# A change to a kernel

A Trainium2 kernel in raw Bass. Each change is traced through the code before it is run; then its result is given, and at the end why.

## The inputs

The reference program's inputs, by name, type and shape:

~~~text
x: float32 [8, 112, 256]
ctx_768: float32 [8, 375, 192]
L0_attn_W_in: float32 [256, 1160]
L0_attn_W_out: float32 [512, 256]
L0_attn_dt_bias: float32 [8]
L0_attn_A_log: float32 [8]
L0_attn_D_skip: float32 [8]
L0_attn_norm_weight: float32 [512]
L0_xattn_Wq: float32 [256, 1024]
L0_xattn_Wk: float32 [192, 1024]
L0_xattn_Wv: float32 [192, 1024]
L0_xattn_Wo: float32 [1024, 256]
L0_xattn_bo: float32 [256]
L0_ffn_Wg: float32 [256, 8]
L0_ffn_W1: float32 [8, 256, 512]
L0_ffn_W2: float32 [8, 512, 256]
L1_attn_wq: float32 [256, 64]
L1_attn_bq: float32 [64]
L1_attn_wqc: float32 [64, 128]
L1_attn_bqc: float32 [128]
L1_attn_wqr: float32 [256, 128]
L1_attn_bqr: float32 [128]
L1_attn_wkv: float32 [256, 64]
L1_attn_bkv: float32 [64]
L1_attn_wkr: float32 [256, 128]
L1_attn_bkr: float32 [128]
L1_attn_wkc: float32 [64, 128]
L1_attn_bkc: float32 [128]
L1_attn_wv: float32 [64, 256]
L1_attn_bv: float32 [256]
L1_attn_wo: float32 [256, 256]
L1_attn_bo: float32 [256]
L1_xattn_Wq: float32 [256, 1024]
L1_xattn_Wk: float32 [192, 1024]
L1_xattn_Wv: float32 [192, 1024]
L1_xattn_Wo: float32 [1024, 256]
L1_xattn_bo: float32 [256]
L1_ffn_base_w: float32 [256, 256]
L1_ffn_base_b: float32 [256]
L1_ffn_lora_A: float32 [256, 8]
L1_ffn_lora_B: float32 [8, 8, 256]
L1_ffn_router_w: float32 [8, 256]
L1_ffn_router_b: float32 [8]
~~~

## The kernel

This version passes the check below. Parts that the changes do not touch are left out, as marked.

~~~python
from contextlib import ExitStack
import numpy as np
import concourse.bass as bass
from concourse import mybir
F32 = mybir.dt.float32
F32R = mybir.dt.float32r
BF16 = mybir.dt.bfloat16
ALU = mybir.AluOpType
ACT = mybir.ActivationFunctionType
AX_X = mybir.AxisListType.X
EXP_LN = "natural_log_exp_and_others"
B, T, D = 8, 112, 256
# ... lines 13 to 15 left out
ST, SP_ = 3, S // 3
# ... lines 17 to 24 left out
INNER = 1024
E0, F0, FM = 8, 512, 4
H1, HD1, R1 = 16, 16, 128
# ... lines 28 to 30 left out
C_ID = 0
# ... lines 32 to 44 left out
def constants():
# ... lines 46 to 56 left out
    inv = 1.0 / np.float32(10000.0) ** (np.arange(PAIRS, dtype=np.float32) / np.float32(PAIRS))
    c[:, C_FREQ:C_FREQ + PAIRS] = inv.astype(np.float64) / (2 * np.pi)
    c[:, C_HEAD:C_HEAD + 8] = (np.arange(128) // HD1)[:, None] == np.arange(8)[None, :]
# ... lines 60 to 64 left out
    last = None
    for k, (lhs, rhs) in enumerate(pairs):
        last = pe.matmul(out, lhs, rhs, start=(k == 0), stop=(k == len(pairs) - 1))
# ... lines 68 to 73 left out
def wait_past(eng, sem, value):
    if not isinstance(value, int) or value > 0:
        eng.wait_ge(sem, value)
class Chain:
    def __init__(self, eng, sem, links):
        self.eng, self.sem, self.links, self.item, self.done = eng, sem, links, 0, links
# ... lines 80 to 84 left out
    def link(self, ins):
        self.done += 1
        ins.then_inc(self.sem, 1)
        self.eng.wait_ge(self.sem, self.item * self.links + self.done)
def skewed(eng, front, back):
# ... lines 90 to 92 left out
    with eng.Fori(0, B // 2 - 1) as j:
        front(2 * j + 2, 0)
        back(2 * j + 1, 1)
# ... lines 96 to 108 stand in the diff
class Core:
    def __init__(self, nc, ctx):
        self.nc = nc
        self.phase_sems = []
        sb = lambda name, shape: ctx.enter_context(nc.sbuf_tensor(name, shape, F32))
# ... lines 114 to 117 left out
        self.bank = [ctx.enter_context(nc.psum_tensor(f"bank{k}", [128, 512], F32)) for k in range(8)]
        self.loaded = ctx.enter_context(nc.semaphore("const_loaded"))
        self.wq, self.wk, self.wv = sb("wq", [128, KD, INNER]), sb("wk", [128, 2, INNER]), sb("wv", [128, 2, INNER])
        self.wo, self.bo = sb("wo", [128, INNER // 128, D]), sb("bo", [T, D])
        self.xw_loaded = ctx.enter_context(nc.semaphore("cross_weights_loaded"))
# ... lines 123 to 129 left out
    def allocate_parts(self, ctx):
        sb = lambda name, shape: ctx.enter_context(self.nc.sbuf_tensor(name, shape, F32))
# ... lines 132 to 136 left out
        self.w_high, self.w_low, self.w_rest, self.w_rest_low = (
            {n: sbr(f"w{n}_{part}", [128, INNER]) for n in "kv"} for part in ("high", "low", "rest", "rest_low"))
    def sem(self, name):
        self.phase_sems.append(self.nc.alloc_semaphore(name=name))
        return self.phase_sems[-1]
# ... lines 142 to 145 left out
    def load_cross_weights(self, sp, d, layer):
        name = f"L{layer}_xattn_W"
        sp.dma_start(self.wk[:, :, :], d[name + "k"].rearrange("(c p) n -> p c n", p=128)).then_inc(self.xw_loaded, 16)
        sp.dma_start(self.wv[:, :, :], d[name + "v"].rearrange("(c p) n -> p c n", p=128)).then_inc(self.xw_loaded, 16)
        sp.dma_start(self.wq[:, :, :], d[name + "q"].rearrange("(c p) n -> p c n", p=128)).then_inc(self.xw_loaded, 16)
        sp.dma_start(self.wo[:, :, :], d[name + "o"].rearrange("(c p) n -> p c n", p=128)).then_inc(self.xw_loaded, 16)
        sp.dma_start(self.bo[:, :], d[f"L{layer}_bo"].broadcast_to([T, D])).then_inc(self.xw_loaded, 16)
# ... lines 153 to 174 left out
def project_time_and_gate(core, d, zs, dt, dta, cosine, sine):
    nc = core.nc
    bank = core.bank
    with ExitStack() as ctx:
        sb = lambda name, shape: ctx.enter_context(nc.sbuf_tensor(name, shape, F32))
# ... lines 180 to 194 left out
        with nc.Block() as block:
# ... lines 196 to 229 left out
            def _(dve):
# ... lines 231 to 251 left out
                chain.link(dve.tensor_scalar(whole[:, :, :], turns[:, :, :], ROUND, ROUND, ALU.add, ALU.subtract))
                chain.link(dve.tensor_tensor(sin_in[:, :, :], turns[:, :, :], whole[:, :, :], ALU.subtract))
                dve.tensor_scalar(cos_in[:, :, :], sin_in[:, :, :], 0.25, None, ALU.add)
                chain.link(dve.tensor_scalar(whole[:, :, :], sin_in[:, :, :], 0.25, 0.5, ALU.add, ALU.is_gt))
                dve.tensor_tensor(cos_in[:, :, :], cos_in[:, :, :], whole[:, :, :], ALU.subtract).then_inc(angles_ready, 1)
# ... lines 257 to 273 left out
def state_space(core, d, zs, dt, dta, cosine, sine):
    nc = core.nc
    bank = core.bank
    with ExitStack() as ctx:
        sb = lambda name, shape: ctx.enter_context(nc.sbuf_tensor(name, shape, F32))
# ... lines 279 to 294 left out
        sem = lambda name: core.sem("ss_" + name)
# ... lines 296 to 304 left out
        rounded = sem("rounded")
        front_chain, middle_chain, end_chain, act_chain = sem("dve_front"), sem("dve_middle"), sem("dve_end"), sem("act")
        with nc.Block() as block:
# ... lines 308 to 319 left out
            def _(pe):
                ident = core.c(128, C_ID, 128)
# ... lines 322 to 336 left out
                def turn(i, p):
# ... lines 338 to 341 left out
                    for g in range(2):
                        for m in range(4):
                            last = pe.transpose(bank[5 + g][:, m * T:(m + 1) * T],
                                                rot[p][:, g, 2 * m:2 * m + 2, :].rearrange("t h n -> t (h n)"), ident[0:T, 0:T])
# ... lines 346 to 361 left out
                def turn_y(i):
                    pe.wait_ge(y2_ready, i + 1)
                    for m in range(4):
                        last = pe.transpose(bank[7][:, m * T:(m + 1) * T], y2[:, m * 128:(m + 1) * 128], ident[0:T, 0:T])
# ... lines 366 to 373 left out
                def turn_state(i):
                    pe.wait_ge(normed_ready, i + 1)
                    for c in range(KD):
                        last = pe.transpose(bank[6][:, c * T:(c + 1) * T], normed[:, c * 128:(c + 1) * 128], ident[0:T, 0:T])
                    last.then_inc(nt_ready, 1)
                def round_(i, p, front, middle, end):
                    if middle:
# ... lines 381 to 385 left out
                    if middle:
# ... lines 387 to 389 left out
                    if end:
                        out_projection(i - 1, not middle)
                    if middle:
# ... lines 393 to 395 left out
                overlapped(pe, round_)
            @block.vector
            def _(dve):
# ... lines 399 to 404 left out
                def rotate(i, p):
# ... lines 406 to 417 left out
                    dve.tensor_tensor(rot[p][:, :, :, 1:2 * PAIRS:2], prod[2][:, :, :, :], prod[3][:, :, :, :],
                                      ALU.subtract).then_inc(rot_ready, 1)
# ... lines 420 to 454 left out
                def normalize(i):
                    dve.wait_ge(rstd_ready, i + 1)
                    chain_e.link(dve.tensor_scalar(normed[:, :], res[:, :], mv[:, 0:1], rstd[:, :], ALU.subtract, ALU.mult))
                    dve.sem_inc(normed_ready, 1)
                    chain_e.link(dve.tensor_copy(core.x[:, i, :], normed[:, :]))
                def round_(i, p, front, middle, end):
                    if middle:
# ... lines 462 to 464 left out
                    if middle:
# ... lines 466 to 472 left out
                    if middle:
# ... lines 474 to 476 left out
                overlapped(dve, round_)
            @block.scalar
            def _(act):
# ... lines 480 to 523 left out
                def round_(i, p, front, middle, end):
                    if middle:
# ... lines 526 to 529 left out
                    if front:
                        copy_projected(i + 1, 1 - p)
                        exp_decay(i + 1, 1 - p)
# ... lines 533 to 539 stand in the diff
                    if not front:
                        return
                    n, q = i + 1, 1 - p
# ... lines 543 to 546 left out
                                       core.rows[:, R_DSKIP:R_DSKIP + H0].unsqueeze(2).broadcast_to([T, H0, P0]),
                                       ALU.mult).then_inc(skip_ready, 1)
                    pool.wait_ge(exp_done, n + 1)
# ... lines 550 to 575 stand in the diff
                overlapped(pool, round_)
                split_ahead()
def cross_attention(core, d, layer):
    nc = core.nc
    G, DH = ((16, 64), (8, 128))[layer]
    PER = 128 // DH
# ... lines 582 to 585 left out
    bank = core.bank
    RA, RB, OUT, NT = "ra", "rb", "out", "nt"
# ... lines 588 to 593 left out
    def jobs(u, heads, front, tail):
        made, count = [], [0, 0]
        for n in range(u + 1):
# ... lines 597 to 599 left out
            if tail and n == U_NT:
                now.append((1, NT, 0))
# ... lines 602 to 605 left out
            if heads and n == U_RA:
# ... lines 607 to 612 left out
    def place(u, what, heads, front, tail):
        return next(n for b, n, kind, a in jobs(u, heads, front, tail) if kind == what)
# ... lines 615 to 619 left out
    with ExitStack() as ctx:
        sb = lambda name, shape: ctx.enter_context(nc.sbuf_tensor(f"x{layer}_{name}", shape, F32))
        pair = lambda name, shape: [sb(f"{name}{p}", shape) for p in range(2)]
        ctx_t, ctx_high, ctx_low, ctx_rest, rest_high = core.ctx_t, core.ctx_high, core.ctx_low, core.ctx_rest, core.rest_high
        w_high, w_low, w_rest, w_rest_low = core.w_high, core.w_low, core.w_rest, core.w_rest_low
        kt, v, qt = pair("kt", [128, M, S]), pair("v", [SP_, ST, INNER]), pair("qt", [128, M, T])
        prob = pair("prob", [T, S])
        prob_t = [[sb(f"prob_t{p}{e}", [SP_, ST, T]) for e in range(PER)] for p in range(2)]
        negmax, total, inv = sb("negmax", [T, G]), sb("total", [T, G]), sb("inv", [T, INNER])
# ... lines 629 to 632 left out
        sem = lambda name: core.sem(f"x{layer}_{name}")
        ctx_loaded = [sem("ctx_loaded0"), sem("ctx_loaded1")]
        job_ready, job_used = [sem("job_ready0"), sem("job_ready1")], [sem("job_used0"), sem("job_used1")]
        s_ready, max_ready, p_ready, pt_ready, pt_copied, pv_done = (
            sem("s_ready"), sem("max_ready"), sem("p_ready"), sem("pt_ready"), sem("pt_copied"), sem("pv_done"))
# ... lines 638 to 644 stand in the diff
        PROB = lambda u, e: prob[e if PER == 2 else u % 2]
        def rounds(eng, round_):
            round_(-1, 1)
            round_(0, 0)
            with eng.Fori(0, B // 2 - 1) as j:
# ... lines 650 to 657 left out
        with nc.Block() as block:
            @block.sync
            def _(sp):
                for i in range(2, B):
                    wait_past(sp, split_done, i - 3)
                    sp.dma_start(ctx_t[i % 2][:, :, :], d["ctx_t"][i].rearrange("(c p) n -> p c n", p=128)).then_inc(ctx_loaded[i % 2], 16)
            @block.gpsimd
            def _(pool):
                chain = Chain(pool, split_chain, 2)
                def split(i, p):
                    chain.start(i - 2)
                    pool.wait_ge(ctx_loaded[p], 8 * i - 8 * p)
                    wait_past(pool, split_done, i - 2)
# ... lines 671 to 675 left out
                    chain.link(pool.tensor_tensor(ctx_low[p][:, :], ctx_t[p][:, 0, :], ctx_high[p][:, :].bitcast(F32), ALU.subtract))
                    pool.tensor_tensor(ctx_rest[p][CB:128, :], ctx_t[p][CB:128, 1, :], rest_high[p][CB:128, :].bitcast(F32),
                                       ALU.subtract).then_inc(split_done, 1)
# ... lines 679 to 681 left out
                def spread(i, half):
                    g = slice(half * G // 2, (half + 1) * G // 2)
                    pool.wait_ge(inv_head_ready, 2 * i + half + 1)
                    pool.wait_ge(split_done, min(i + 1, B - 2))
                    wait_past(pool, inv_ready, 2 * i + half)
                    pool.tensor_copy(inv[:, half * 512:(half + 1) * 512].rearrange("t (g e) -> t g e", e=DH),
# ... lines 688 to 697 left out
            def _(pe):
                ident = core.c(128, C_ID, 128)
                context = lambda q, cols: dict(high=ctx_high[q][:, cols], low=ctx_low[q][:, cols], rest=ctx_rest[q][:, cols],
                                               last=ctx_rest[q][:, cols])
                weights = lambda n, cols: dict(high=w_high[n][:, cols], low=w_low[n][:, cols], rest=w_rest[n][:, cols],
                                               last=w_rest_low[n][:, cols])
# ... lines 704 to 711 left out
                def turn(i, u):
                    for e in range(PER):
# ... lines 714 to 716 left out
                        for k in range(ST):
                            last = pe.transpose(T_BANK(u, e)[0:SP_, k * T:(k + 1) * T], PROB(u, e)[:, k * SP_:(k + 1) * SP_], ident[0:T, 0:T])
                        last.then_inc(pt_ready, 1)
                def weigh(i, u, p):
# ... lines 721 to 725 left out
                    for k in range(ST):
                        for e in range(PER):
                            g = u * PER + e
                            last = pe.matmul(bank[6 + u // HU][e * DH:(e + 1) * DH, at:at + T], v[p][:, k, g * DH:(g + 1) * DH],
                                             prob_t[u % 2][e][:, k, :], start=(k == 0), stop=(k == ST - 1))
                    last.then_inc(pv_done, 1)
                def job(i, p, b, n, kind, a):
                    q = 1 - p
                    heads, out = parts(i)[0], bank[b]
# ... lines 735 to 737 left out
                            last = accumulate(pe, out[:, m * T:(m + 1) * T], [
                                (core.wq[:, c, (4 * a + m) * 128:(4 * a + m + 1) * 128], core.xt[:, c, bass.ts(i + 1, T)])
                                for c in range(KD)])
                    elif kind == "k":
                        if a == 0:
                            wait_past(pe, split_done, i)
                        last = accumulate(pe, out[:, 0:SE], exact_products(
                            weights("k", slice(a * 128, (a + 1) * 128)), context(q, slice(0, SE))))
                    elif kind == "v":
                        last = accumulate(pe, out[0:SP_, :], exact_products(
                            context(q, slice(a // 2 * SP_, (a // 2 + 1) * SP_)), weights("v", slice(a % 2 * 512, (a % 2 + 1) * 512))))
                    elif kind in (RA, RB):
                        pe.wait_ge(inv_ready, 2 * i + (1 if kind == RA else 0))
                        for m in range(HU):
                            u = a * HU + m
                            last = pe.transpose(out[:, m * T:(m + 1) * T], inv[:, u * 128:(u + 1) * 128], ident[0:T, 0:T])
# ... lines 754 to 756 left out
                    else:
                        pe.wait_ge(normed_ready, i)
                        for c in range(KD):
                            last = pe.transpose(out[:, c * T:(c + 1) * T], normed[:, c * 128:(c + 1) * 128], ident[0:T, 0:T])
                    last.then_inc(job_ready[b], 1)
                def round_(i, p):
                    heads, front, tail = parts(i)
                    for u in range(U):
                        if heads:
# ... lines 766 to 774 left out
                        for b, n, kind, a in jobs(u, heads, front, tail):
                            job(i, p, b, n, kind, a)
                        if front and not heads and u == U_KEYS:
                            scores(i + 1, 0, 1 - p)
                rounds(pe, round_)
            def empty(eng, i, p, b, n, kind, a, copy):
                q, src = 1 - p, bank[b]
                eng.wait_ge(job_ready[b], before(i, b) + n + 1)
# ... lines 783 to 790 left out
                assert kind == NT
                return copy(core.xt[:, :, bass.ts(i - 1, T)], src[:, 0:2 * T].rearrange("d (c t) -> d c t", c=KD), None)
            @block.vector
            def _(dve):
                chain = Chain(dve, dve_chain, 5)
                def copy(out, in_, scale):
                    if scale is None:
                        return dve.tensor_copy(out, in_)
                    return dve.tensor_scalar(out, in_, scale, None, ALU.mult)
# ... lines 800 to 805 left out
                def copy_turned(i, u):
                    for e in range(PER):
                        dve.wait_ge(pt_ready, (i * U + u) * PER + e + 1)
                        dve.tensor_copy(prob_t[u % 2][e][:, :, :], T_BANK(u, e)[0:SP_, 0:ST * T]
                                        .rearrange("s (k t) -> s k t", k=ST)).then_inc(pt_copied, 1)
                def invert(i, half):
                    g = slice(half * G // 2, (half + 1) * G // 2)
                    dve.wait_ge(p_ready, i * G + (half + 1) * G // 2)
                    dve.reciprocal(inv_head[:, g], total[:, g]).then_inc(inv_head_ready, 1)
# ... lines 815 to 830 left out
                def normalize(i):
                    dve.wait_ge(rstd_ready, i)
                    chain.link(dve.tensor_scalar(normed[:, :], res[:, :], mv[:, 0:1], rstd[:, :], ALU.subtract, ALU.mult))
                    dve.sem_inc(normed_ready, 1)
                    chain.link(dve.tensor_copy(core.x[:, i - 1, :], normed[:, :]))
                def round_(i, p):
                    heads, front, tail = parts(i)
                    for u in range(U):
                        if tail and u == 0:
                            invert(i - 1, 1)
                        if heads:
# ... lines 842 to 848 left out
                        if tail and u == 1:
                            divide(i - 1, 1, before(i, 0) + place(0, RB, heads, front, tail) + 1)
                        if heads and u == U_RA + 1:
                            divide(i, 0, before(i, 0) + place(U_RA, RA, heads, front, tail) + 1)
                        for b, n, kind, a in jobs(u, heads, front, tail):
                            if b == 1 and kind == OUT:
                                residual(i, before(i, 1) + n)
                            elif b == 1:
                                empty(dve, i, p, b, n, kind, a, copy).then_inc(job_used[1], 1)
                        if tail and u == U_NT - 1:
# ... lines 859 to 864 stand in the diff
                chain = Chain(act, act_chain, 1)
                def copy(out, in_, scale):
                    if scale is None:
                        return act.copy(out, in_)
                    return act.activation(out, in_, ACT.Copy, scale=scale)
# ... lines 870 to 880 left out
                def round_(i, p):
                    heads, front, tail = parts(i)
                    for u in range(U):
                        if heads:
# ... lines 885 to 890 left out
                        for b, n, kind, a in jobs(u, heads, front, tail):
                            if b == 0:
                                empty(act, i, p, b, n, kind, a, copy).then_inc(job_used[0], 1)
                        if front and not heads and u == U_KEYS:
# ... lines 895 to 897 left out
def wide_cross_attention(core, d):
    nc = core.nc
    layer = 1
    G, DH = 8, 128
# ... lines 902 to 904 left out
    bank = core.bank
    QUERY, CTX_MAIN, CTX_REST, OUT, NT = "query", "ctx_main", "ctx_rest", "out", "nt"
# ... lines 907 to 910 left out
    def jobs(i, u, late):
        if u in (0, 1, 3) and not late:
            m, a = i // 2 + 1, i % 2 * 3 + (0, 1, None, 2)[u]
            return [(QUERY, m, a)] if m < B // 2 and i < B else []
        if u == 0 and late and i + 1 < B:
            return [(CTX_REST, i + 1)]
        if u == 1 and late and i + 1 < B:
# ... lines 918 to 924 stand in the diff
    for job_ in [j for i in range(B + 1) for u in range(J) for late in range(2) for j in jobs(i, u, late)]:
        number[job_] = len(number)
# ... lines 927 to 931 left out
    with ExitStack() as ctx:
        sb = lambda name, shape: ctx.enter_context(nc.sbuf_tensor(f"x{layer}_{name}", shape, F32))
# ... lines 934 to 941 left out
        negmax, total, inv = sb("negmax", [T, G]), sb("total", [T, G]), sb("inv", [T, G])
        res, normed = sb("res", [T, D]), sb("normed", [T, D])
        stats, mv, rstd, pad = sb("stats", [T, 6]), sb("mv", [T, 2]), sb("rstd", [T, 1]), sb("pad", [T, 1])
        sem = lambda name: core.sem(f"x{layer}_{name}")
# ... lines 946 to 956 left out
        with nc.Block() as block:
# ... lines 958 to 965 left out
            def _(pool):
                pool.wait_ge(core.xw_loaded, 80 * (layer + 1))
# ... lines 968 to 970 left out
            def _(pe):
                ident = core.c(128, C_ID, 128)
                def prepare(n, job_):
                    out, kind = PRE_BANK[n % 2], job_[0]
                    wait_past(pe, pre_used[n % 2], n // 2)
                    if kind == "turn":
                        _, name, c, g = job_
                        w = dict(q=core.wq, k=core.wk, v=core.wv)[name]
                        rows = 128 if name == "q" or c == 0 else CB
                        for k in range(512 // rows):
                            h = 4 * g + k
                            last = pe.transpose(out[:, k * rows:(k + 1) * rows], w[0:rows, c, h * 128:(h + 1) * 128], ident[0:rows, 0:rows])
# ... lines 983 to 1014 left out
                def work(out, job_):
# ... lines 1016 to 1021 left out
                    elif kind == CTX_MAIN:
                        for k in range(ST):
                            last = pe.transpose(out[0:SP_, k * 128:(k + 1) * 128], ctx_t[i % 2][:, 0, k * SP_:(k + 1) * SP_], ident)
                    elif kind == CTX_REST:
                        for k in range(ST):
                            last = pe.transpose(out[0:SP_, k * CB:(k + 1) * CB], ctx_t[i % 2][0:CB, 1, k * SP_:(k + 1) * SP_],
                                                ident[0:CB, 0:CB])
# ... lines 1029 to 1031 left out
                    else:
                        for c in range(KD):
                            last = pe.transpose(out[:, c * T:(c + 1) * T], normed[:, c * 128:(c + 1) * 128], ident[0:T, 0:T])
                    return last
                def job(job_):
# ... lines 1037 to 1046 left out
                    elif kind == NT:
# ... lines 1048 to 1068 left out
                def turn(i, j):
                    w = i * J + j
                    wait_past(pe, pt_copied, 2 * w)
                    for e in range(2):
                        pe.wait_ge(p_ready, 2 * w + e + 1)
                        for k in range(ST):
                            last = pe.transpose(T_BANK[e][0:SP_, k * T:(k + 1) * T], prob[w % 2][e][:, k * SP_:(k + 1) * SP_], ident[0:T, 0:T])
                        last.then_inc(pt_ready, 1)
                def weigh(i, half):
# ... lines 1078 to 1085 left out
                    cols, heads, c = slice(half * 2 * T, (half + 1) * 2 * T), slice(2 * half, 2 * half + 2), cn[i % 2]
                    turned = lambda e, k: pt[e][:, k, heads, :].rearrange("s j t -> s (j t)")
# ... lines 1088 to 1094 left out
                pe.wait_ge(core.xw_loaded, 80 * (layer + 1))
# ... lines 1096 to 1116 left out
            def empty(job_, src, copy):
                kind, i = job_[0], job_[1]
                if kind == "turn":
                    _, name, c, g = job_
                    w = dict(q=wq_t, k=wk_t, v=wv_t)[name]
# ... lines 1122 to 1138 left out
                assert kind == NT
# ... lines 1140 to 1145 left out
            def _(dve):
                chain = Chain(dve, dve_chain, 5)
                def copy(out, in_, scale):
                    if scale is None:
                        return dve.tensor_copy(out, in_)
                    return dve.tensor_scalar(out, in_, scale, None, ALU.mult)
# ... lines 1152 to 1160 left out
                def normalize_heads(i, j):
                    w = i * J + j
                    dve.wait_ge(e_ready, 2 * w + 2)
                    dve.reciprocal(inv[:, 2 * j:2 * j + 2], total[:, 2 * j:2 * j + 2]).then_inc(inv_ready, 1)
                    dve.wait_ge(inv_ready, w + 1)
                    for e in range(2):
                        g = 2 * j + e
                        dve.tensor_scalar(prob[w % 2][e][:, :], prob[w % 2][e][:, :], inv[:, g:g + 1], None, ALU.mult).then_inc(p_ready, 1)
# ... lines 1169 to 1185 left out
                def normalize(i):
                    dve.wait_ge(rstd_ready, i + 1)
                    chain.link(dve.tensor_scalar(normed[:, :], res[:, :], mv[:, 0:1], rstd[:, :], ALU.subtract, ALU.mult))
# ... lines 1189 to 1221 left out
                def copy(out, in_, scale):
                    if scale is None:
                        return act.copy(out, in_)
                    return act.activation(out, in_, ACT.Copy, scale=scale)
# ... lines 1226 to 1281 left out
def mixture(core, d):
    nc = core.nc
    bank = core.bank
    HALF = N // 2
    HI = B // 2
    with ExitStack() as ctx:
        sb = lambda name, shape: ctx.enter_context(nc.sbuf_tensor("moe_" + name, shape, F32))
# ... lines 1289 to 1299 left out
        per = {n: sb(n, [T, B]) for n in ("max", "sum", "inv", "best", "pick", "sum2", "inv2")}
        stats, mv, rstd, pad = sb("stats", [T, B, 6]), sb("mv", [T, B, 2]), sb("rstd", [T, B, 1]), sb("pad", [T, 1])
        sem = lambda name: core.sem("moe_" + name)
# ... lines 1303 to 1306 left out
        high_done, low_done, w_rounded, w_split = sem("high_done"), sem("low_done"), sem("w_rounded"), sem("w_split")
# ... lines 1308 to 1310 left out
        def rounds(eng, round_):
            round_(0, 0)
            with eng.Fori(0, E0 // 2 - 1) as j:
# ... lines 1314 to 1320 left out
        with nc.Block() as block:
            @block.sync
            def _(sp):
                sp.dma_start(wg[:, :, :], d["L0_ffn_Wg"].rearrange("(c p) n -> p c n", p=128)).then_inc(wg_loaded, 16)
                def load(e, p):
                    wait_past(sp, w_split, e - 1)
# ... lines 1327 to 1335 left out
            def _(pe):
# ... lines 1337 to 1356 left out
                def round_(e, p):
                    own, before = parts(e)
                    if own:
                        pe.wait_ge(w_split, e + 1)
# ... lines 1361 to 1373 left out
                ident = core.c(128, C_ID, 128)
                pe.wait_ge(normed_ready, 1)
                for b in range(B // 2):
                    for u in range(2):
                        for c in range(KD):
                            at = (u * KD + c) * T
                            last = pe.transpose(bank[b][:, at:at + T], core.x[:, 2 * b + u, c * 128:(c + 1) * 128], ident[0:T, 0:T])
                    last.then_inc(nt_ready, 1)
            @block.vector
            def _(dve):
# ... lines 1384 to 1393 left out
                dve.tensor_tensor(xt_low[:, :, :], core.xt[:, :, :], xt_high[:, :, :].bitcast(F32), ALU.subtract).then_inc(xt_split, 1)
                dve.wait_ge(w_rounded, 1)
                dve.tensor_tensor(w1_low[0][:, :, :], w1[0][:, :, :], w1_high[0][:, :, :].bitcast(F32), ALU.subtract)
                dve.tensor_tensor(w2_low[0][:, :, :], w2[0][:, :, :], w2_high[0][:, :, :].bitcast(F32), ALU.subtract).then_inc(w_split, 1)
                dve.wait_ge(logits_ready, 1)
                link(dve.tensor_reduce(s["max"], logits, AX_X, ALU.max))
                tt(g["shifted"], logits, wide("max"), ALU.subtract).then_inc(shifted_ready, 1)
                dve.wait_ge(e_ready, 1)
                link(dve.tensor_reduce(s["sum"], g["e"], AX_X, ALU.add))
                link(dve.reciprocal(s["inv"], s["sum"]))
                link(tt(g["prob"], g["e"], wide("inv"), ALU.mult))
# ... lines 1405 to 1417 left out
                link(dve.reciprocal(s["inv2"], s["sum2"]))
# ... lines 1419 to 1429 left out
                def low(e, half):
                    for m in range(FM):
# ... lines 1432 to 1434 left out
                        dve.tensor_tensor(h_low[half][:, m, :], sq[m % 2][:, :], h_high[half][:, m, :].bitcast(F32),
                                          ALU.subtract).then_inc(low_done, 1)
                def split_low(e, p):
                    dve.wait_ge(w_rounded, e + 1)
                    dve.tensor_tensor(w1_low[p][:, :, :], w1[p][:, :, :], w1_high[p][:, :, :].bitcast(F32), ALU.subtract)
                    dve.tensor_tensor(w2_low[p][:, :, :], w2[p][:, :, :], w2_high[p][:, :, :].bitcast(F32),
                                      ALU.subtract).then_inc(w_split, 1)
# ... lines 1442 to 1457 left out
                for i in range(B):
                    last = dve.tensor_scalar(core.x[:, i, :], core.x[:, i, :], mv[:, i, 0:1], rstd[:, i, :], ALU.subtract, ALU.mult)
# ... lines 1460 to 1523 left out
def low_rank_experts(core, d, out):
    nc = core.nc
    bank = core.bank
    W = W_LORA
    with ExitStack() as ctx:
        sb = lambda name, shape, dt=F32: ctx.enter_context(nc.sbuf_tensor("lora_" + name, shape, dt))
# ... lines 1530 to 1533 left out
        top, total, inv = sb("top", [T, B]), sb("total", [T, B]), sb("inv", [T, B])
        gm, gm_t = sb("gm", [T, B, E1, RK]), sb("gm_t", [E1 * RK, B, T])
        stats, mv, rstd, pad = sb("stats", [T, B, 6]), sb("mv", [T, B, 2]), sb("rstd", [T, B, 1]), sb("pad", [T, 1])
        sem = lambda name: core.sem("lora_" + name)
# ... lines 1538 to 1542 left out
        with nc.Block() as block:
# ... lines 1544 to 1550 left out
            def _(pe):
                ident = core.c(128, C_ID, 128)
# ... lines 1553 to 1558 left out
                for i in range(B):
                    last = pe.transpose(bank[i // 4][0:E1 * RK, i % 4 * T:(i % 4 + 1) * T],
                                        gm[:, i, :, :].rearrange("t e r -> t (e r)"), ident[0:T, 0:T])
# ... lines 1562 to 1571 left out
            def _(dve):
# ... lines 1573 to 1581 left out
                dve.tensor_tensor(shifted[:, :, :], logits, wide(top), ALU.subtract).then_inc(shifted_ready, 1)
# ... lines 1583 to 1587 left out
                chain.link(dve.reciprocal(inv[:, :], total[:, :]))
                chain.link(dve.tensor_tensor(gate[:, :, :], e[:, :, :], wide(inv), ALU.mult))
# ... lines 1590 to 1603 left out
                for i in range(B):
                    dve.tensor_scalar(core.x[:, i, :], core.x[:, i, :], mv[:, i, 0:1], rstd[:, i, :], ALU.subtract,
# ... lines 1606 to 1614 left out
                chain.link(act.activation(rstd[:, :, :], mv[:, :, 1:2], ACT.Ln))
                act.activation(rstd[:, :, :], rstd[:, :, :], ACT.Exp, scale=-0.5).then_inc(rstd_ready, 1)
def latent_attention(core, d):
# ... lines 1618 to 1624 stand in the diff
        sbw = lambda name, shape: whole.enter_context(nc.sbuf_tensor("la_" + name, shape, F32))
        lat = sbw("lat", [128, N])
        qg, kg = sbw("qg", [128, KD, N]), sbw("kg", [128, KD, N])
        wv, wo, rows = core.la_wv, core.la_wo, core.la_rows
        sem = lambda name: core.sem("la_" + name)
# ... lines 1630 to 1692 left out
        with ExitStack() as ctx:
# ... lines 1694 to 1696 left out
            v = pair("v", [T, H1, AUG])
            masked = pair("masked", [T, GB, T])
            prob = pair("prob", [T, GB, T])
# ... lines 1700 to 1710 stand in the diff
            mask_chain, divide_chain, end_chain, act_chain = sem("dve_mask"), sem("dve_divide"), sem("dve_end"), sem("act")
            with nc.Block() as block:
                @block.gpsimd
                def _(pool):
                    def round_(n, parity, front, middle, end):
# ... lines 1716 to 1718 left out
                        wait_past(pool, s_ready, NG * (i - 1))
                        for c in range(KD):
                            pool.tensor_tensor(k_sep[p][:, c, :, :], kg[:, c, bass.ts(i, T)].unsqueeze(1).broadcast_to([128, 8, T]),
                                               core.c(128, C_HEAD, 8).unsqueeze(2).broadcast_to([128, 8, T]), ALU.mult)
                        wait_past(pool, v_ready, i - 1)
# ... lines 1724 to 1730 stand in the diff
                def _(pe):
                    ident = core.c(128, C_ID, 128)
                    def scores(i, p, j):
                        if j == 0:
                            pe.wait_ge(sep_ready, i + 1)
                        wait_past(pe, s_used, NG * (i - 1) + j + 1 if not isinstance(i, int) or i else 0)
                        heads = slice(j % 2 * GB, (j % 2 + 1) * GB)
                        pe.matmul(bank[j][0:T, 0:GB * T], q[p][:, j // 2, :],
                                  k_sep[p][:, j // 2, heads, :].rearrange("d h t -> d (h t)"), start=True, stop=True).then_inc(s_ready, 1)
                    def values(i, p):
                        wait_past(pe, nt_copied, i - 1)
                        pe.matmul(bank[4][0:T, 0:D], lat_i[p][:, :], wv[:, :], start=True, stop=True).then_inc(v_ready, 1)
                    def turn(i, j):
                        pe.wait_ge(e_done, NG * i + j + 1)
                        wait_past(pe, et_copied, NG * i + j - 1)
                        for hh in range(GB):
                            last = pe.transpose(bank[5 + j % 2][0:T, hh * T:(hh + 1) * T], prob[j % 2][:, hh, :], ident[0:T, 0:T])
                        last.then_inc(et_ready, 1)
                    def weigh(i, p, j):
                        pe.wait_ge(et_copied, NG * i + j + 1)
                        if j == 0:
                            pe.wait_ge(v_copied, i + 1)
# ... lines 1753 to 1762 stand in the diff
                        wait_past(pe, nt_copied, i)
                        for c in range(KD):
                            last = pe.transpose(bank[4][:, c * T:(c + 1) * T], o[:, c * 128:(c + 1) * 128], ident[0:T, 0:T])
# ... lines 1766 to 1769 left out
                    def turn_state(i):
                        pe.wait_ge(normed_ready, i + 1)
                        for c in range(KD):
                            last = pe.transpose(bank[4][:, c * T:(c + 1) * T], normed[:, c * 128:(c + 1) * 128], ident[0:T, 0:T])
                        last.then_inc(nt_ready, 1)
                    def round_(i, p, front, middle, end):
                        for j in range(NG):
                            if middle:
                                turn(i, j)
                            if end and j == 0:
                                turn_output(i - 1, not middle)
                            if middle and j > 0:
# ... lines 1782 to 1784 left out
                            if end and j == 2:
                                out_projection(i - 1)
                        if middle:
# ... lines 1788 to 1793 stand in the diff
                            values(i + 1, 1 - p)
                    pe.wait_ge(wo_loaded, 48)
                    overlapped(pe, round_)
                @block.vector
                def _(dve):
                    chain_m, chain_d, chain_e = Chain(dve, mask_chain, 2 * NG), Chain(dve, divide_chain, 1), Chain(dve, end_chain, 5)
                    def add_bias(i, p):
                        dve.wait_ge(v_ready, i + 1)
                        wait_past(dve, o_ready, i - 1)
                        dve.tensor_tensor(v[p][:, :, 0:HD1], bank[4][0:T, 0:D].rearrange("t (h e) -> t h e", h=H1),
                                          rows[:, 0, :].rearrange("t (h e) -> t h e", h=H1), ALU.add).then_inc(v_copied, 1)
                    def mask(i, j):
                        chain_m.resume(i, 2 * j)
                        dve.wait_ge(s_ready, NG * i + j + 1)
                        m = masked[j % 2]
                        t = top[:, GB * j:GB * (j + 1)]
                        wait_past(dve, e_done, NG * i + j - 1)
                        chain_m.link(dve.tensor_tensor(m[:, :, :], bank[j][0:T, 0:GB * T].rearrange("t (h s) -> t h s", h=GB),
                                                       core.c(T, C_CAUSAL, T).unsqueeze(1).broadcast_to([T, GB, T]), ALU.add))
                        dve.sem_inc(s_used, 1)
                        chain_m.link(dve.tensor_reduce(t, m[:, :, :], AX_X, ALU.max))
# ... lines 1815 to 1824 stand in the diff
                    def residual(i):
                        chain_e.start(i)
                        chain_e.link(dve.tensor_tensor(res[:, :], core.x[:, i, :], rows[:, 1, :], ALU.add))
# ... lines 1828 to 1833 left out
                    def normalize(i):
                        dve.wait_ge(rstd_ready, i + 1)
                        chain_e.link(dve.tensor_scalar(normed[:, :], res[:, :], mv[:, 0:1], rstd[:, :], ALU.subtract, ALU.mult))
                        dve.sem_inc(normed_ready, 1)
                        dve.tensor_copy(core.x[:, i, :], normed[:, :])
                    def round_(i, p, front, middle, end):
                        if middle:
# ... lines 1841 to 1847 left out
                        if middle:
# ... lines 1849 to 1855 left out
                    overlapped(dve, round_)
                @block.scalar
                def _(act):
                    chain = Chain(act, act_chain, 1)
                    act.preload_act_table_set(EXP_LN)
                    def exps(i, j):
                        act.wait_ge(masked_ready, NG * i + j + 1)
                        wait_past(act, et_ready, NG * i + j - 1)
                        act.activation(prob[j % 2][:, :, :], masked[j % 2][:, :, :], ACT.Exp, scale=HD1 ** -0.5).then_inc(e_done, 1)
# ... lines 1865 to 1870 stand in the diff
                        act.copy(ot[:, :, :], bank[4][:, 0:KD * T].rearrange("d (c t) -> d c t", c=KD)).then_inc(ot_copied, 1)
                    def deviation(i):
                        chain.start(i)
# ... lines 1874 to 1879 left out
                    def round_(i, p, front, middle, end):
                        for j in range(NG):
                            if middle and j > 0:
                                exps(i, j)
                            if end and j == 0:
                                copy_output(i - 1)
                            if middle and j > 0:
# ... lines 1887 to 1892 stand in the diff
                            deviation(i - 1)
                            copy_state(i - 1)
                    overlapped(act, round_)
def build(nc, d, out):
    with ExitStack() as ctx:
        core = Core(nc, ctx)
# ... lines 1899 to 1962 left out
~~~

## The check

Each version is built for the chip and then run in the instruction-level simulator with its race detector on. The run must end, and the outputs must be finite and agree with the reference within bounds. A version can fail by a data race, a semaphore race, a deadlock, NaN or inf, wrong values, a read of memory that it has not written, or a refusal by the build. The simulator fills memory that was never written with NaN and refuses most reads of bytes that still belong to an earlier tile. The race detector takes semaphore waits and drains, with what follows from them, as order. Queue order serves between TensorE's matmuls and transposes, except in the row-tile case below; on another engine it does not order a compute instruction's write after an earlier compute instruction's read, whatever the distance. It also counts as data races, when nothing orders them, two engines on one PSUM bank and 32-partition quadrant, reads included; two matmuls from different row tiles of one tiling mode into one bank and quadrant; and two Pool instructions in which different Q7 cores both read or both write the same 16 partitions, the cores being counted from each operand's start partition. A wait on an engine's compute instruction covers its earlier compute instructions. Most reads of SBUF or PSUM bytes last written under another tensor's name are refused, padding included.

## Change 1, to the kernel above

~~~diff
--- before.py
+++ after.py
@@ -96,13 +96,15 @@
         front(2 * j + 3, 1)
         back(2 * j + 2, 0)
     back(B - 1, 1)
-def overlapped(eng, round_):
+def overlapped(eng, round_, ahead_of_last=None):
     round_(-1, 1, True, False, False)
     round_(0, 0, True, True, False)
     with eng.Fori(0, B // 2 - 1) as j:
         round_(2 * j + 1, 1, True, True, True)
         round_(2 * j + 2, 0, True, True, True)
     round_(B - 1, 1, False, True, True)
+    if ahead_of_last:
+        ahead_of_last()
     round_(B, 0, False, False, True)
 def nothing(item, p):
     pass
@@ -533,7 +535,12 @@
                     if end:
                         deviation(i - 1)
                         copy_state(i - 1)
-                overlapped(act, round_)
+                def round_weights():
+                    act.wait_ge(core.xw_loaded, 80)
+                    for n, w in (("k", core.wk), ("v", core.wv)):
+                        act.copy(core.w_high[n][:, :], w[:, 0, :])
+                        act.copy(core.w_rest[n][:, :], w[:, 1, :])
+                overlapped(act, round_, round_weights)
             @block.gpsimd
             def _(pool):
                 def round_(i, p, front, middle, end):
@@ -550,26 +557,17 @@
                     pool.tensor_tensor(decay[q][:, :, :], decay[q][:, :, :],
                                        core.c(T, C_TRI, T).unsqueeze(1).broadcast_to([T, H0, T]), ALU.mult).then_inc(decay_ready, 1)
                 def split_ahead():
-                    w = dict(k=core.wk, v=core.wv)
-                    pool.wait_ge(core.xw_loaded, 80)
-                    for n in "kv":
-                        pool.tensor_copy(core.w_high[n][:, :], w[n][:, 0, :])
-                        last = pool.tensor_copy(core.w_rest[n][:, :], w[n][:, 1, :])
-                    last.then_inc(rounded, 1)
                     pool.wait_ge(core.ctx_first, 32)
                     for p in range(2):
                         pool.tensor_copy(core.ctx_high[p][:, :], core.ctx_t[p][:, 0, :])
                         pool.tensor_copy(core.rest_high[p][:, :], core.ctx_t[p][:, 1, :])
                         last = pool.tensor_copy(core.ctx_rest[p][0:CB, :], core.ctx_t[p][0:CB, 1, :])
                     last.then_inc(rounded, 1)
-                    pool.wait_ge(rounded, 2)
-                    for n in "kv":
-                        pool.tensor_tensor(core.w_low[n][:, :], w[n][:, 0, :], core.w_high[n][:, :].bitcast(F32), ALU.subtract)
-                        pool.tensor_tensor(core.w_rest_low[n][:, :], w[n][:, 1, :], core.w_rest[n][:, :].bitcast(F32), ALU.subtract)
+                    pool.wait_ge(rounded, 1)
                     for p in range(2):
                         last = pool.tensor_tensor(core.ctx_low[p][:, :], core.ctx_t[p][:, 0, :], core.ctx_high[p][:, :].bitcast(F32), ALU.subtract)
                     last.then_inc(rounded, 1)
-                    pool.wait_ge(rounded, 3)
+                    pool.wait_ge(rounded, 2)
                     for p in range(2):
                         pool.tensor_tensor(core.ctx_rest[p][CB:128, :], core.ctx_t[p][CB:128, 1, :],
                                            core.rest_high[p][CB:128, :].bitcast(F32), ALU.subtract)
@@ -638,7 +636,7 @@
         inv_head_ready, inv_ready, ot_ready = sem("inv_head_ready"), sem("inv_ready"), sem("ot_ready")
         var_ready, rstd_ready, normed_ready = sem("var_ready"), sem("rstd_ready"), sem("normed_ready")
         dve_chain, act_chain = sem("dve"), sem("act")
-        split_chain, split_done = sem("split_chain"), sem("split_done")
+        split_chain, split_done, w_split = sem("split_chain"), sem("split_done"), sem("w_split")
         bias_added = sem("bias_added")
         S_BANK = lambda u, e: bank[2 + (e if PER == 2 else u % 2)]
         T_BANK = lambda u, e: bank[4 + (e if PER == 2 else u % 2)]
@@ -859,6 +857,10 @@
                             normalize(i)
                         if front and not heads and u == U_KEYS:
                             row_max(i + 1, 0)
+                for name, w in (("k", core.wk), ("v", core.wv)):
+                    dve.tensor_tensor(w_low[name][:, :], w[:, 0, :], w_high[name][:, :].bitcast(F32), ALU.subtract)
+                    dve.tensor_tensor(w_rest_low[name][:, :], w[:, 1, :], w_rest[name][:, :].bitcast(F32),
+                                      ALU.subtract).then_inc(w_split, 1)
                 rounds(dve, round_)
             @block.scalar
             def _(act):
@@ -918,7 +920,9 @@
             return [(CTX_MAIN, i + 1)]
         if u == 2 and late and i > 0:
             return [(OUT, i - 1)]
-        if u == 3 and late and i > 0:
+        if u == 2 and not late and i > 1:
+            return [(NT, i - 2)]
+        if u == 3 and late and i == B:
             return [(NT, i - 1)]
         return []
     number = {}
@@ -1618,7 +1622,7 @@
     nc = core.nc
     bank = core.bank
     HALF, HI = N // 2, B // 2
-    AUG = HD1 + 1
+    AUG = 32
     GB = 4
     NG = H1 // GB
     with ExitStack() as whole:
@@ -1700,11 +1704,13 @@
             prob_t = pair("prob_t", [T, GB, T])
             top = sb("top", [T, H1])
             inv, o, ot = sb("inv", [T, H1, 1]), sb("o", [T, D]), sb("ot", [128, KD, T])
+            weighed = sb("weighed", [128, NG, T])
             res, normed = sb("res", [T, D]), sb("normed", [T, D])
             stats, mv, rstd, pad = sb("stats", [T, 6]), sb("mv", [T, 2]), sb("rstd", [T, 1]), sb("pad", [T, 1])
             ones_set, sep_ready, v_ready, v_copied, s_ready = sem("ones_set"), sem("sep_ready"), sem("v_ready"), sem("v_copied"), sem("s_ready")
             s_used, masked_ready, e_done, et_ready, et_copied, o_ready = (
                 sem("s_used"), sem("masked_ready"), sem("e_done"), sem("et_ready"), sem("et_copied"), sem("o_ready"))
+            zeros_set, ov_copied, ob_ready = sem("zeros_set"), sem("ov_copied"), sem("ob_ready")
             on_ready, ot_ready, ot_copied, out_ready = sem("on_ready"), sem("ot_ready"), sem("ot_copied"), sem("out_ready")
             var_ready, rstd_ready, normed_ready, nt_ready, nt_copied = (
                 sem("var_ready"), sem("rstd_ready"), sem("normed_ready"), sem("nt_ready"), sem("nt_copied"))
@@ -1724,7 +1730,11 @@
                         pool.tensor_copy(lat_i[p][:, :], lat[0:LAT, bass.ts(i, T)])
                         pool.tensor_copy(q[p][:, :, :], qg[:, :, bass.ts(i, T)]).then_inc(sep_ready, 1)
                     for p in range(2):
-                        last = pool.memset(v[p][:, :, HD1:AUG], 1.0)
+                        last = pool.memset(v[p][:, :, HD1:AUG], 0.0)
+                    last.then_inc(zeros_set, 1)
+                    pool.wait_ge(zeros_set, 1)
+                    for p in range(2):
+                        last = pool.memset(v[p][:, :, HD1:HD1 + 1], 1.0)
                     last.then_inc(ones_set, 1)
                     overlapped(pool, round_)
                 @block.tensor
@@ -1753,10 +1763,15 @@
                             wait_past(pe, on_ready, i)
                         for hh in range(GB):
                             h = GB * j + hh
-                            last = pe.matmul(bank[7][0:T, h * AUG:(h + 1) * AUG], prob_t[j % 2][:, hh, :], v[p][:, h, :],
+                            last = pe.matmul(bank[7][hh * AUG:(hh + 1) * AUG, j * T:(j + 1) * T], v[p][:, h, :], prob_t[j % 2][:, hh, :],
                                              start=True, stop=True)
                         if j == NG - 1:
                             last.then_inc(o_ready, 1)
+                    def turn_back(i):
+                        pe.wait_ge(ov_copied, i + 1)
+                        for j in range(NG):
+                            last = pe.transpose(bank[7][0:T, j * 128:(j + 1) * 128], weighed[:, j, :], ident)
+                        last.then_inc(ob_ready, 1)
                     def turn_output(i, alone):
                         pe.wait_ge(on_ready, i + 1)
                         pe.wait_ge(v_copied, i + (1 if alone else 2))
@@ -1788,6 +1803,8 @@
                             weigh(i, p, NG - 1)
                         if front:
                             scores(i + 1, 1 - p, NG - 1)
+                        if middle:
+                            turn_back(i)
                         if end:
                             turn_state(i - 1)
                         if front:
@@ -1815,10 +1832,10 @@
                         dve.tensor_tensor(m[:, :, :], m[:, :, :], t.unsqueeze(2).broadcast_to([T, GB, T]),
                                           ALU.subtract).then_inc(masked_ready, 1)
                     def divide(i):
-                        dve.wait_ge(o_ready, i + 1)
+                        dve.wait_ge(ob_ready, i + 1)
                         av = bank[7][0:T, 0:H1 * AUG].rearrange("t (h e) -> t h e", h=H1)
                         chain_d.start(i)
-                        chain_d.link(dve.reciprocal(inv[:, :, :], av[:, :, HD1:AUG]))
+                        chain_d.link(dve.reciprocal(inv[:, :, :], av[:, :, HD1:HD1 + 1]))
                         wait_past(dve, ot_ready, i)
                         dve.tensor_tensor(o[:, :].rearrange("t (h e) -> t h e", h=H1), av[:, :, 0:HD1],
                                           inv[:, :, :].broadcast_to([T, H1, HD1]), ALU.mult).then_inc(on_ready, 1)
@@ -1865,6 +1882,9 @@
                     def copy_turned(i, j):
                         act.wait_ge(et_ready, NG * i + j + 1)
                         act.copy(prob_t[j % 2][:, :, :], bank[5 + j % 2][0:T, 0:GB * T].rearrange("s (h t) -> s h t", h=GB)).then_inc(et_copied, 1)
+                    def copy_weighed(i):
+                        act.wait_ge(o_ready, i + 1)
+                        act.copy(weighed[:, :, :], bank[7][:, 0:NG * T].rearrange("d (j t) -> d j t", j=NG)).then_inc(ov_copied, 1)
                     def copy_output(i):
                         act.wait_ge(ot_ready, i + 1)
                         wait_past(act, out_ready, i)
@@ -1887,6 +1907,7 @@
                                 copy_turned(i, j - 1)
                         if middle:
                             copy_turned(i, NG - 1)
+                            copy_weighed(i)
                         if front:
                             exps(i + 1, 0)
                         if end:
~~~

### Trace

1. Hunks in order.
 - `overlapped` gains `ahead_of_last`, called between `round_(B - 1, ...)` and `round_(B, ...)`.
 - `state_space` ScalarE: `round_weights` waits `xw_loaded` 80 and copies `wk`/`wv` into `w_high` and `w_rest`.
 - `state_space` Pool: `split_ahead` loses the weight copies and subtractions; the `rounded` waits become 1 and 2.
 - `cross_attention`: new semaphore `w_split`.
 - `cross_attention` VectorE: four subtractions before `rounds(dve, round_)` write `w_low` and `w_rest_low`, with `then_inc(w_split, 1)` per name.
 - `wide_cross_attention`: `NT` moves to `u == 2` early for i > 1; the last stays at i == B, u == 3.
 - `latent_attention`: `AUG` 17 to 32; new `weighed`, `zeros_set`, `ov_copied`, `ob_ready`; swapped matmul operands in bank 7; `turn_back`, `copy_weighed`; `divide` waits `ob_ready`.

2. `overlapped` with B = 8: rounds -1, 0, the Fori pairs (1,2), (3,4), (5,6), then 7, then the hook, then 8. Other callers pass nothing, so the hook is None for them. On ScalarE it issues four copies once. Their input is covered by `act.wait_ge(core.xw_loaded, 80)`: five DMAs of 16 make 80, so all of `wk` and `wv` has landed. Could the wait stall ScalarE for ever? It would if the load itself waited on ScalarE's last round; the call to `load_cross_weights` is left out, so this stays unjudged.

3. `rounded` now gets 1 after the context copies, 2 after `ctx_low`. `pool.wait_ge(rounded, 1)` precedes the `ctx_low` subtraction, which reads `ctx_high`; `pool.wait_ge(rounded, 2)` precedes the `CB:128` writes of `ctx_rest`. Each increment sits on the last instruction of its group, so the counts match. No third increment is needed by a printed line. Closed.

4. The removed Pool block wrote `w_low` and `w_rest_low` inside `state_space`, a whole block before TensorE read them. Now VectorE writes them in the same block in which TensorE reads them. Its own inputs, `w_high` and `w_rest`, come from ScalarE's copies in the earlier block, all 128 partitions and 1024 columns of them; the crossing from block to block is the one the removed Pool writes also used.

5. Who waits on `w_split`? The increments are `...ALU.subtract).then_inc(w_split, 1)`, reaching 1 after "k" and 2 after "v". The name did not exist in `cross_attention` before; the one in `mixture` is local to that function. Omitted lines are unchanged, so none of them can refer to the new semaphore. No changed line holds a wait on it. It is raised and never waited on.

6. Does another wait order the writes before the reads? The reader is `exact_products(weights("k", ...), context(q, ...))`, with `w_low` and `w_rest_low` among its operands. Its printed guard is `if a == 0: wait_past(pe, split_done, i)`. In the first round i = -1, `wait_past` emits nothing for a value not above 0, and `split_done` is Pool's anyway. In that round split_done says nothing about VectorE.

7. The remaining candidate is the reuse of a job bank. `empty(act, ...)` raises `job_used[0]` and `empty(dve, ...)` raises `job_used[1]`. A wait on a VectorE drain would cover the earlier subtractions, since VectorE issues them first. The `job_used` wait stands in left-out lines 735 to 737, and the placing of q, k and v on banks in 599 to 612. A k job on bank 0 has only ScalarE to wait for there, and the first job of bank 1 has nothing drained to wait for. Only a schedule in which the first k job follows a drained VectorE job would be ordered. With M = 1024/128 = 8 there are 8 k jobs, 2 q jobs of four blocks and 6 v jobs over two banks. A k job on bank 0 before any VectorE-drained predecessor is the natural layout, though the exact list is unseen.

8. Timing: each subtraction is [128, 1024] fp32 with two SBUF inputs. The Trainium skill's VectorE page gives fp32 `tensor_tensor` only the 1x mode, so each lasts about 1.2 us, and four take close to 5 us. TensorE reaches the first k job after at most two small q jobs. So the reads probably fall inside the writes, and the detector needs only the missing order.

9. Wide attention: NT runs at i = 2..8 for items 0..6, then item 7 at i = 8, u = 3 late; eight in all, none twice. `normed` for item i-1 must survive until NT(i-1) in round i+1 at u = 2 early; `normalize(i)` follows OUT(i), at u = 2 late of that round, issued on TensorE after NT(i-1). VectorE's wait on OUT covers it. Bank use after renumbering rests on left-out lines.

10. Latent attention matmul: `v[p][:, h, :]` is [112, 32] stationary, `prob_t` [112, 112] moving, output 32 partitions at hh*32 and columns j*112. The last column is 448, inside one 512-column bank; starts 0/32/64/96 suit column tiles, and the row tile is the same for all. Each is a single `start=True` group. By the Trainium skill's PSUM page the clear reaches bits only, in that quadrant, so finished neighbours keep their data.

11. `copy_weighed` reads all 128 partitions after `o_ready`; every one is written, since the padding of `v` is memset to 0.0, and ones are set after `pool.wait_ge(zeros_set, 1)`. `turn_back` waits `ov_copied`, writes [112, 128] at j*128, up to column 512. `divide` then finds head h = 4j + hh at 32h, with the sum at column 16. Bank 7 is handed on by `o_ready`, `ov_copied`, `ob_ready`, `on_ready`. `weighed` is rewritten only after the next `o_ready`, which TensorE raises after the earlier `turn_back`. ScalarE copies before `exps(i + 1, 0)`, so no cycle shows.

12. Growth here is 1920 bytes for the two `v` and 1792 for `weighed`; the total cannot be formed.

13. The finding is that `w_split` is never waited on, so TensorE's reads of `w_low` and `w_rest_low` in round -1 have no printed order after VectorE's writes. A read of unwritten memory could be reported instead, but the missing order is expected to be reported first. The residual doubt is an unseen job list that puts a VectorE-drained job ahead of the first k job. The forecast is a data race.

Verdict before the run: it fails with a data race (chance of passing: 8 in 100).

### Result

The version failed with a data race.

~~~text
RaceCondition: Single-core race (core 0)
READ(wk_low) without proper synchronization with prior op WRITE(wk_low) which is DVE instruction #172, but this READ is only synchronized with DVE instructions through #171.
Prior Instruction I-2489 : DVE TensorTensor out=[dt.float32r@wk_low_set:[[1024, 128], [1, 1024]]] in=[dt.float32@wk_set:[[2048, 128], [1, 1024]], dt.float32@wk_high_set:[[1024, 128], [1, 1024]]] op=AluOpType.subtract 
Current Instruction I-1202 :  PE Matmult out=[dt.float32@bank0_set:[[512, 128], [1, 376]]] in=[dt.float32r@ctx_high0_set:[[376, 128], [1, 376]], dt.float32r@wk_low_set:[[1024, 128], [1, 128]]] start_tensor_calc=False stop_tensor_calc=False tile_size=(128, 128) tile_position=(0, 0) 
~~~

## Trying a fix

Step 5 found it. PE Matmult I-1202 into bank0 reads wk_low, while the VectorE subtraction I-2489, DVE #172, writes it; PE is ordered only through DVE #171. One `w_split` wait at 2 before TensorE's rounds covers wk and wv, whichever job comes first.

~~~diff
--- before.py
+++ after.py
@@ -775,4 +775,5 @@
                         if front and not heads and u == U_KEYS:
                             scores(i + 1, 0, 1 - p)
+                pe.wait_ge(w_split, 2)
                 rounds(pe, round_)
             def empty(eng, i, p, b, n, kind, a, copy):
~~~

The count reaches 2 only after the subtractions for "k" and "v", and a wait on the last covers VectorE's earlier ones, so every read of `w_low` and `w_rest_low` follows its write. The subtractions wait for nothing from TensorE, so no cycle forms. The race stopped the run early: the left-out bank use of wide attention and the new bank 7 hand-over in latent attention could still hide a fault. Chance of passing: 82 in 100.

The patched version passed the check.

The run confirms that ordering TensorE after both `w_split` increments closes the race, and that no later fault stops the check; the patched version was not run on a chip. The wait cures the fault but adds more order than needed: jobs that read no low part wait too, and "k" jobs wait for the "v" subtractions. Waits inside the "k" and "v" branches of `job` would add less order.

## Why change 1 failed

The original kernel wrote these tensors on Pool in `state_space`, before the block that reads them, and the crossing from block to block protected the reads. The change took that protection away.

The rule comes from the Trainium skill's architecture page: engines run independently and only semaphores order them. An increment orders nothing until a wait counts it, and the reader must come after that wait. A chip can therefore multiply stale or half-written low parts (not run).

The trace in hindsight. The forecast was right, by the true cause. Steps 5 and 6 decided it.

One slip: step 10 says "The last column is 448"; `j * T:(j + 1) * T` with j = 3 is 336:448, so the last is 447, still inside 512.

Step 7 guessed the bank layout from left-out lines; bank0 in the message confirms a "k" job there. Step 8's "at most two small q jobs" also rests on left-out lines and stays unsettled.

The patched version keeps the `xw_loaded` wait, the new NT order and the bank 7 path. Its pass settles the open stall in step 2 and the bank use in step 9 for the simulator.

To carry over. When a change moves a producer from an earlier block to another engine inside the reader's block, look for a wait that puts the reader's first use after the writes, on the new semaphore or on a later increment of the producer.
